# A change to a kernel

A Trainium2 kernel in raw Bass. Each change is traced through the code before it is run; then its result is given, and at the end why.

## The inputs

From the reference program:

~~~python
kernel_name = 'mk_seq_preln_d1_jaxref_r8_fcc31f'
_drawn_inputs = setup_inputs
def setup_inputs(seed: int=0):
    np.random.seed(seed)
    _w = jnp.asarray
    def _L0_attn_setup():
        import jax, jax.numpy as jnp
        import numpy as np
        B, T, C = (64, 32, 128)
        N_HEAD, HEAD_SIZE, KV_RANK = (16, 64, 128)
        BLOCK_SIZE = 32
        key = jax.random.key(seed)
        ks = jax.random.split(key, 5)
        HD = N_HEAD * HEAD_SIZE
        def init(k, shape):
            fan_in = shape[0]
            bound = 1.0 / np.sqrt(fan_in)
            return jax.random.uniform(k, shape, jnp.float32, -bound, bound)
        return {'x': jax.random.normal(ks[0], (B, T, C), jnp.float32), 'w_kv_down': init(ks[1], (C, KV_RANK)), 'w_kv_up': init(ks[2], (KV_RANK, 2 * HD)), 'w_q': init(ks[3], (C, HD)), 'w_out': init(ks[4], (HD, C))}
    _L0_attn_in = _L0_attn_setup()
    def _L0_ffn_setup():
        import jax, jax.numpy as jnp
        import numpy as np
        D_MODEL = 128
        HIDDEN = 512
        NUM_EXPERTS = 8
        TOP_K = 2
        DEPTH = 12
        DEPTH_SCALE = 1.0 / np.sqrt(DEPTH)
        key = jax.random.key(seed)
        k_x, k_r, k_g, k_u, k_d = jax.random.split(key, 5)
        s_in = 1.0 / np.sqrt(D_MODEL)
        s_hid = 1.0 / np.sqrt(HIDDEN)
        return {'x': jax.random.normal(k_x, (2, 256, D_MODEL), dtype=jnp.float32), 'Wr': jax.random.normal(k_r, (D_MODEL, NUM_EXPERTS), dtype=jnp.float32) * s_in, 'Wg': jax.random.normal(k_g, (NUM_EXPERTS, D_MODEL, HIDDEN), dtype=jnp.float32) * s_in, 'Wu': jax.random.normal(k_u, (NUM_EXPERTS, D_MODEL, HIDDEN), dtype=jnp.float32) * s_in, 'Wd': jax.random.normal(k_d, (NUM_EXPERTS, HIDDEN, D_MODEL), dtype=jnp.float32) * s_hid}
    _L0_ffn_in = _L0_ffn_setup()
    _d = {'L0_attn_x': _L0_attn_in['x'], 'L0_attn_w_kv_down': _L0_attn_in['w_kv_down'], 'L0_attn_w_kv_up': _L0_attn_in['w_kv_up'], 'L0_attn_w_q': _L0_attn_in['w_q'], 'L0_attn_w_out': _L0_attn_in['w_out'], 'L0_ffn_Wr': _L0_ffn_in['Wr'], 'L0_ffn_Wg': _L0_ffn_in['Wg'], 'L0_ffn_Wu': _L0_ffn_in['Wu'], 'L0_ffn_Wd': _L0_ffn_in['Wd']}
    _x0 = _d['L0_attn_x']
    _d['L0_attn_x'] = jax.random.normal(jax.random.fold_in(jax.random.key(seed), 1), (8, 512, 128), dtype=_x0.dtype)
    del _x0
    return _d
def setup_inputs(seed=0):
    import zlib
    import numpy as np
    out = dict(_drawn_inputs(seed))
    spreads = {}
    factors = {'L0_attn_w_q': 6.597}
    for name, (base, spread) in spreads.items():
        noise = np.random.default_rng([zlib.crc32(name.encode()), seed]).standard_normal(out[name].shape)
        drawn = base * np.exp(spread * noise) if base else spread * noise
        out[name] = jnp.asarray(drawn.astype(out[name].dtype))
    for name, factor in factors.items():
        out[name] = (out[name] * factor).astype(out[name].dtype)
    return out
~~~

## The kernel

This version passes the check below. Parts that the changes do not touch are left out, as marked.

~~~python
from contextlib import ExitStack
import numpy as np
import concourse.bass as bass
from concourse import mybir
F32 = mybir.dt.float32
F32R = mybir.dt.float32r
BF16 = mybir.dt.bfloat16
I32 = mybir.dt.int32
U32 = mybir.dt.uint32
ALU = mybir.AluOpType
ACT = mybir.ActivationFunctionType
AX = mybir.AxisListType
P = 128
B, T, C = 8, 512, 128
NT = T // P
NH, HD = 16, 64
NP = NH // 2
R = 128
NTOK = B * T
TILES = NTOK // P
RING = 4
E, HID, K = 8, 512, 2
HC = HID // P
STEPS = B * NP
REGION = NTOK
XB = 4
FILLS = NP
ORDER = [1, 0, 2, 3]
POS = {i: k for k, i in enumerate(ORDER)}
ROW = C + 2
PAIR = 2 * P
SLOTS = (NTOK * K + E * (P - 1)) // P
COUNTED = B - 2
WIDE = 17
BROAD = 2 * WIDE
ALL = WIDE + SLOTS - BROAD
SPOTS = 2 * RING
assert COUNTED * T * K - E * (PAIR - 1) > (WIDE - 1) * PAIR
SCALE = HD ** -0.5
DEPTH_SCALE = 12 ** -0.5
EPS = 1e-5
MASKED = -1e30
# ... lines 43 to 48 stand in the diff
        eng.wait_ge(sem, count)
def first_slot(t):
    return 2 * t if t < WIDE else t + WIDE
def tile_of(j):
    return j // 2 if j < BROAD else j - WIDE
def slots_of(t):
    return range(first_slot(t), first_slot(t + 1))
def landings(j):
    return 16 * (j // RING + 1) if j >= 0 else 0
def layer(nc, x, w_down, w_up, w_q, w_out, Wr, Wg, Wu, Wd, out):
    ctx = ExitStack()
    with ctx:
        def sb(name, shape, dt=F32):
            return ctx.enter_context(nc.sbuf_tensor(name, shape, dt))
        def sem(name):
            return ctx.enter_context(nc.semaphore(name))
        rows_dram = nc.dram_tensor("routed_rows", [E * REGION + P, ROW], F32).ap()
        X = sb("X", [P, TILES, C])
        XT = sb("XT", [P, 2, NTOK], F32R)
        Wb = sb("Wb", [P, E, 1024], F32R)
        Wo_sb = sb("Wo_sb", [P, 2, NP, C], F32R)
        W_ffn = sb("W_ffn", [P, E, 2 * HID])
        W_dn = sb("W_dn", [P, E, HC, C])
        prob = sb("prob", [P, 2 * 1280])
        PT = sb("PT", [P, 2, NT, NT, P])
        qk_sb = sb("qk_sb", [P, 2, 2, T], F32R)
        v_sb = sb("v_sb", [P, 2, NT, T])
# ... lines 76 to 101 left out
        dest = sb("dest", [P, K, NT])
# ... lines 103 to 108 left out
        gap = sb("gap", [P, NT])
        gap_exp = sb("gap_exp", [P, NT])
        weight = sb("weight", [P, K, NT])
# ... lines 112 to 135 left out
        up_lo = XT[:, :, :].rearrange("p a n -> p (a n)").rearrange("p (e n) -> p e n", e=E)
        X_flat = X[:, :, :].rearrange("p a n -> p (a n)")
        x_in_tile = [X_flat[:, q * 2 * ROW:(q + 1) * 2 * ROW].rearrange("p (a r) -> p a r", a=2) for q in range(RING)]
        past, jumps = (X_flat[0:1, o:o + SLOTS * (E - 1)].rearrange("p (j e) -> p j e", e=E - 1) for o in (3 * T, 4 * T))
        xT_tile = [xT_sb[:, q, :, :] for q in range(2)]
        xT_plain = X_flat[:, 2 * ROW * RING:2 * ROW * RING + PAIR]
        w_plain = X_flat[:, 2 * ROW * RING + PAIR:2 * ROW * RING + PAIR + 2 * HID]
        half_up = [qk_sb[:, q, :, :].rearrange("p a (b n) -> p a b n", b=2) for q in range(2)]
        up_halves = [w.rearrange("p e (b h n) -> p e h b n", b=2, h=2) for w in (up_hi, up_lo)]
        ffn_halves = W_ffn[:, :, :].rearrange("p e (b h n) -> p e h b n", b=2, h=2)
        silu_sb = [prob[:, q * T:(q + 1) * T] for q in range(2)]
        h_sb = [prob[:, (2 + q) * T:(3 + q) * T] for q in range(2)]
        hT_sb = [PT[:, a, 0, :, :].rearrange("p i q -> p (i q)") for a in range(2)]
        eo_sb = [o[:, q * C:(q + 1) * C] for o in (prob[:, 4 * T:5 * T], v_sb[:, 0, 0, :]) for q in range(RING)]
        w_up_sb = W_ffn[:, 0:2, :].rearrange("p a n -> p (a n)")
        w_q_sb = W_ffn[:, 2, :]
        w_down_sb = W_ffn[:, 4, 0:R]
        Wq, Wk, Wv = ([Wb[:, a, :] for a in blocks] for blocks in ((2, 3), (6, 7), (0, 4)))
        low_ps = ctx.enter_context(nc.psum_tensor("low_ps", [P, 2 * T], F32))
        mid_ps = ctx.enter_context(nc.psum_tensor("mid_ps", [P, 2 * T], F32))
        top_ps = ctx.enter_context(nc.psum_tensor("top_ps", [P, 2 * T], F32))
        out_ps = ctx.enter_context(nc.psum_tensor("out_ps", [P, T], F32))
        post_ps = ctx.enter_context(nc.psum_tensor("post_ps", [P, T], F32))
        y_ps = low_ps[:, T:2 * T]
        g_ps = [top_ps[:, 0:T], top_ps[:, T:2 * T]]
        u_ps = [mid_ps[:, 0:T], mid_ps[:, T:2 * T]]
# ... lines 162 to 167 stand in the diff
        SPLIT_LO = {STEPS - 20: [1], STEPS - 12: [5]}
        PLAIN, DIRECT = 2, 4
        SPLIT_ORDER = [1, 5, 0, 4, 2, 6, 3, 7]
        def scores_at(i, h):
            ps, o = [(mid_ps, 384), (low_ps, 0), (mid_ps, 0), (top_ps, 0)][i]
            return ps[:, h * T + o:h * T + o + P * (i + 1)]
        def p_pair(i):
            o = P * i * (i + 1)
            return prob[:, o:o + 2 * P * (i + 1)].rearrange("p (h k) -> p h k", h=2)
        def p_at(i, h):
            o = 128 * i * (i + 1) + h * 128 * (i + 1)
            return prob[:, o:o + 128 * (i + 1)]
        def pt_ps(i):
            w = P * (i + 1)
            if i < 2:
                ps, o = (mid_ps, T) if i == 0 else (low_ps, 0)
                return ps[:, o:o + 2 * w].rearrange("p (h j q) -> p h j q", h=2, q=P)
            ps = {2: low_ps, 3: top_ps}[i]
            return ps[:, :].rearrange("p (h n) -> p h n", h=2)[:, :, 0:w].rearrange("p h (j q) -> p h j q", q=P)
        def pt_sb(i):
            return PT[:, :, 0:i + 1, i, :]
        H = T // 2
        def first_xT(half):
            return low_ps[:, half * T:half * T + H]
        def first_qk(half, a):
            return mid_ps[:, a * T:a * T + H] if half == 0 else (top_ps[:, T:T + H], post_ps[:, 0:H])[a]
# ... lines 194 to 197 left out
        S = {n: sem(n) for n in (
# ... lines 199 to 205 left out
            "logits_ready", "routing", "chosen_done", "gap_done", "gap_exp_done", "ranks_ready", "rows_done", "rows_written", "rows_late", "dest_done", "base_set",
            "wr_in", "zero_tile", "ffn_up_in", "ffn_down_in", "table_done", "tabling", "split_hi", "split_lo",
# ... lines 208 to 211 left out
        def _(sp):
# ... lines 213 to 217 left out
            def load_q(name, o, end):
                sp.dma_start(w_q_sb[:, o:end], w_q[:, o:end]).then_inc(w_in[name], 16)
# ... lines 220 to 267 left out
        def _(pool):
# ... lines 269 to 272 left out
            nc.gpsimd.memset(base_e[:, :], float(np.e))
# ... lines 274 to 291 left out
            def pre_rstd(b):
                seen(pool, S["aggr_a"], NT * b + NT)
                nc.gpsimd.tensor_tensor(rstd_a[:, :], mv_a[:, :, 1], eps[:, :], ALU.add).then_inc(S["rstd_a"], 1)
# ... lines 295 to 300 left out
            nc.gpsimd.tensor_copy(dest[:, :, :].rearrange("p k t -> p (k t)"), const_i[:, 0:K * NT]).then_inc(consts, 1)
# ... lines 302 to 310 left out
            def pre_norm(b):
                seen(pool, S["rstd_a"], 2 * b + 2)
                for t in range(NT):
                    nc.gpsimd.tensor_scalar(xn_sb[t], X[:, NT * b + t, :],
                                            mv_a[:, t, 0:1], rstd_a[:, t:t + 1], ALU.subtract, ALU.mult).then_inc(S["xn_done"], 1)
            def post_xn2(b):
# ... lines 317 to 319 left out
                for t in range(NT):
                    nc.gpsimd.tensor_scalar(routed[:, 0, t, 0:C], X[:, NT * b + t, :],
                                            mv[:, t, 0:1], rstd[:, t:t + 1], ALU.subtract, ALU.mult).then_inc(S["xn2_done"], 1)
            def norm(n, i):
                seen(pool, S["inv_done"], NT * n + POS[i] + 1)
                nc.gpsimd.tensor_tensor(p_pair(i), p_pair(i),
                                        row_inv[:, i, :].unsqueeze(2).to_broadcast([P, 2, P * (i + 1)]),
                                        ALU.mult).then_inc(S["norm_done"], 1)
            def post_rstd(b):
                seen(pool, S["stats2"], 8 * b + 8)
                nc.gpsimd.tensor_tensor(rstd[:, 0:NT], mv[:, 0:NT, 1], eps[:, :], ALU.add).then_inc(S["rstd2"], 1)
                seen(pool, S["rstd2"], 2 * b + 1)
                nc.gpsimd.tensor_tensor(rstd[:, 0:NT], rstd[:, 0:NT], power[:, 0:NT], ALU.pow).then_inc(S["rstd2"], 1)
            def post_scatter(b, first, end):
                if first == 0:
                    seen(pool, S["rows_done"], 2 * b + 2)
                    nc.gpsimd.tensor_tensor(gate_p[:, :], eps[:, 0:1], eps[:, 0:1], ALU.add)
# ... lines 337 to 342 left out
            def post_gap(b):
                seen(pool, S["gap_done"], b + 1)
                nc.gpsimd.tensor_tensor(gap_exp[:, :], base_e[:, :], gap[:, :], ALU.pow).then_inc(S["gap_exp_done"], 1)
# ... lines 346 to 358 left out
            def step(n, k, pre=None, post=None, fills=False):
                for i in ORDER:
                    norm(n, i)
                if pre is not None and k == 2:
                    pre_rstd(pre)
                    pre_norm(pre)
                if post is not None and k == 3:
# ... lines 366 to 369 left out
                if post is not None and k in SCATTERS:
# ... lines 371 to 383 left out
            def scatter_slot(j, landing=None):
# ... lines 385 to 391 left out
                nc.gpsimd.indirect_dma_start(
                    out=out, out_offset=bass.IndirectOffsetOnAxis(ap=meta_row[:, spot:spot + 1], axis=0),
                    in_=eo_sb[spot], in_offset=None, bounds_check=NTOK + RING * P - 1, oob_is_err=True,
                    compute_op=ALU.add).then_inc(S[f"eo_out{q}"], 16)
# ... lines 396 to 411 left out
        def _(act):
            act.dma_start(w_up_sb[:, 0:P], w_up[:, 0:P]).then_inc(w_in["k_first"], 16)
            act.dma_start(w_q_sb[:, 0:P], w_q[:, 0:P]).then_inc(w_in["q_first"], 16)
            act.wait_ge(S["wdT_ready"], 1)
            nc.scalar.activation(wdT[:, :], post_ps[:, 0:P], ACT.Copy).then_inc(S["wdT_copied"], 1)
            def w_hi(W, half, ps=None):
                if ps is None:
                    act.wait_ge(w_in[f"q{half}"], 16)
                    ps = w_q_sb[:, half * T:(half + 1) * T]
# ... lines 421 to 424 left out
            def first_weights_hi():
# ... lines 426 to 428 left out
                nc.scalar.activation(Wq[0][:, 0:P], w_q_sb[:, 0:P], ACT.Copy).then_inc(S["whi_first"], 1)
# ... lines 430 to 432 left out
            def rest_q_hi():
                act.wait_ge(w_in["q0"], 16)
                nc.scalar.activation(Wq[0][:, P:T], w_q_sb[:, P:T], ACT.Copy).then_inc(S["whi_done"], 1)
# ... lines 436 to 453 left out
            def y_copy(n):
                seen(act, S["y_ready"], n + 1)
                nc.scalar.activation(y_sb[:, :], y_ps, ACT.Copy).then_inc(S["y_copied"], 1)
# ... lines 457 to 459 left out
            def exp_head(n, i, h):
                seen(act, S["max_done"], 8 * n + 2 * POS[i] + h + 1)
                nc.scalar.activation(p_at(i, h), p_at(i, h), ACT.Exp, bias=neg_max[:, i, h:h + 1], scale=-1.0,
# ... lines 463 to 469 left out
            def step(n, k, cur=True, nxt=True, pre=None, post=None, v=True):
# ... lines 471 to 476 left out
                y_copy(n - 1)
# ... lines 478 to 481 left out
                if pre is not None and k == 3:
                    pre_hi(pre)
                if post is not None and k == 4:
                    post_xn2T(post)
                if post is not None and k == 6:
                    post_gap(post)
                    post_second(post)
                if post is not None and k == 7:
                    post_columns(post)
                if n == STEPS - 1:
# ... lines 492 to 494 left out
                if n == STEPS - 3:
# ... lines 496 to 499 left out
                    post_out(n // NP - 1)
                if cur:
                    t3_copy(n)
            def split_hi(e):
                act.wait_ge(S["ffn_up_in"], 32 * E)
                if e in (0, 4):
                    act.wait_ge(S["v_ready"], B * NP)
                if e in (2, 3, 6, 7):
                    act.wait_ge(S["qk_ready"], 2 * STEPS)
                nc.scalar.activation(up_hi[:, e, :], W_ffn[:, e, :], ACT.Copy).then_inc(S["split_hi"], 1)
            def post_out(b):
                seen(act, S["out_ready"], NP * (b + 1))
                seen(act, S["logits_ready"], b)
                nc.scalar.activation(outT[:, :], out_ps[:, :], ACT.Copy).then_inc(S["outT_copied"], 1)
            def post_xn2T(b):
                seen(act, S["xn2T_ready"], b + 1)
                nc.scalar.activation(xn2T[:, :], post_bank(b), ACT.Copy).then_inc(S["xn2T_copied"], 1)
            def post_second(b):
                seen(act, S["xn2_done"], 4 * b + 4)
                seen(act, S["rows_written"], 16 * (K * NT * min(b, COUNTED) + FILLS + 1))
                seen(act, S["rows_late"], 16 * K * NT * (b - COUNTED))
                nc.scalar.activation(routed[:, 1, :, 0:C], routed[:, 0, :, 0:C], ACT.Copy).then_inc(S["rows_copied"], 1)
            def post_columns(b):
                seen(act, S["rows_copied"], b + 1)
                seen(act, S["dest_done"], b + 1)
                nc.scalar.activation(routed[:, :, :, C + 1], dest[:, :, :], ACT.Copy).then_inc(S["rows_done"], 1)
                seen(act, S["routing"], ROUTING * (b + 1))
# ... lines 527 to 533 stand in the diff
            exps(0, 0)
            exps(0, 2)
            act.wait_ge(S["kv_ready"], 2)
            w_hi(Wv, 0, post_ps[:, :])
            exps(0, 3)
            qk_hi(1)
            act.wait_ge(S["kv_ready"], 3)
            w_hi(Wv, 1, post_ps[:, :])
            act.wait_ge(wo_in, 16)
            nc.scalar.activation(Wo_sb[:, 0, :, :], Wo_in, ACT.Copy).then_inc(S["wo_hi"], 1)
            for bank, t in step0:
                v_copy(t, 0, t, bank)
            t3_copy(0)
            act.wait_ge(S["kv_ready"], 4)
            w_hi(Wk, 1, post_ps[:, :])
            w_hi(Wq, 1)
            for k in range(1, NP + 1):
                step(k, k, pre=1)
            for m in range(1, B - 1):
                for k in range(1, NP + 1):
                    step(NP * m + k, k, pre=m + 1, post=m - 1)
            def plain_weights():
                act.wait_ge(S["table_done"], 1)
                e = nc.scalar.value_load(table[0:1, 0, 0:1], min_val=0, max_val=E - 1)
                nc.scalar.activation(w_plain, W_ffn[:, bass.ds(e, 1), :].rearrange("p e n -> p (e n)"), ACT.Copy).then_inc(S["w_plain"], 1)
            def plain_xT():
                seen(act, S["x_tile_T"], 1)
                nc.scalar.activation(xT_plain, post_ps[:, 0:PAIR], ACT.Copy).then_inc(S["x_plain"], 1)
            def unit_hi(j):
                e = nc.scalar.value_load(table[0:1, 0, bass.ds(first_slot(tile_of(j)), 1)], min_val=0, max_val=E - 1)
                seen(act, S["s_ready"], NT * STEPS)
                nc.scalar.activation(half_up[j % 2][:, 0, :, :], ffn_halves[:, bass.ds(e, 1), j % 2, :, :].rearrange("p e b n -> p (e b) n"),
                                     ACT.Copy).then_inc(S["unit_hi"], 1)
            def unit_copy(j):
                e = nc.scalar.snap(nc.scalar.value_load(table[0:1, 0, bass.ds(first_slot(tile_of(j)), 1)], min_val=0, max_val=E - 1))
                if j == DIRECT:
                    act.wait_ge(S["split_lo"], E)
# ... lines 571 to 584 left out
            def tile_hT(j):
                i = j - BROAD
                seen(act, S["hT_ready"], i + 1)
                seen(act, S["eo_ready"], i - 1)
                nc.scalar.activation(hT_sb[i % 2][:, :], out_ps[:, :], ACT.Copy).then_inc(S["hT_copied"], 1)
            def turn(j):
                t = tile_of(j)
                if j == slots_of(t)[-1] and t + 1 < ALL:
                    tile_xT(t + 1)
                if PLAIN <= j + 1 < DIRECT:
                    unit_hi(j + 1)
                elif DIRECT <= j + 1 < BROAD:
                    unit_copy(j + 1)
                if j > BROAD:
                    tile_hT(j - 1)
                if j < SLOTS:
                    tile_silu(j)
            def late(j):
                if j == 0:
                    post_out(B - 1)
                    split_hi(7)
                if j == 4:
                    post_xn2T(B - 1)
                    post_second(B - 1)
                if j == 13:
                    post_columns(B - 1)
# ... lines 611 to 618 stand in the diff
        @block.vector
        def _(dve):
            nc.vector.memset(idle_bf[:, :], 0.0).then_inc(S["idle_set"], 1)
            dve.wait_ge(consts, 5)
            def pre_stats(b):
                dve.wait_ge(x_in[b], 16)
                for t in range(NT):
                    nc.vector.bn_stats(stats_a[:, t, :], X[:, NT * b + t, :])\
                        .then_inc(S["stats_a"], 1)
                seen(dve, S["stats_a"], NT * b + NT)
                for t in range(NT):
                    nc.vector.bn_aggr(mv_a[:, t, :], stats_a[:, t, :]).then_inc(S["aggr_a"], 1)
            def pre_norm(b):
                seen(dve, S["rstd_a"], 2 * b + 2)
                for t in range(NT):
                    nc.vector.tensor_scalar(xn_sb[t], X[:, NT * b + t, :],
                                            mv_a[:, t, 0:1], rstd_a[:, t:t + 1], ALU.subtract, ALU.mult).then_inc(S["xn_done"], 1)
            def pre_lo(b):
                seen(dve, S["xThi_done"], b + 1)
                o = slice(b * T, (b + 1) * T)
                nc.vector.tensor_tensor(XT[:, 1, o], post_ps[:, :], XT[:, 0, o].bitcast(F32), ALU.subtract).then_inc(S["xTlo_done"], 1)
            pre_stats(0)
            def w_lo(W, half, count, ps):
                dve.wait_ge(S["whi_done"], count)
                o = slice(half * T, (half + 1) * T)
                nc.vector.tensor_tensor(W[1][:, o], ps, W[0][:, o].bitcast(F32), ALU.subtract).then_inc(S["wlo_done"], 1)
            def first_weights_lo():
# ... lines 646 to 648 left out
                nc.vector.tensor_tensor(Wq[1][:, 0:P], w_q_sb[:, 0:P], Wq[0][:, 0:P].bitcast(F32), ALU.subtract).then_inc(S["wlo_first"], 1)
# ... lines 650 to 652 left out
            def rest_q_lo():
                dve.wait_ge(S["whi_done"], 2)
                nc.vector.tensor_tensor(Wq[1][:, P:T], w_q_sb[:, P:T], Wq[0][:, P:T].bitcast(F32), ALU.subtract).then_inc(S["wlo_done"], 1)
# ... lines 656 to 674 left out
            def max_head(n, i, h):
# ... lines 676 to 679 left out
                nc.vector.tensor_tensor_reduce(out=p_at(i, h), in0=scores_at(i, h), in1=mask[:, T - w:T],
                                               scale=-SCALE, scalar=BIG, op0=ALU.add, op1=ALU.min,
                                               accum_out=neg_max[:, i, h:h + 1]).then_inc(S["max_done"], 1)
            def inv(n, i):
                seen(dve, S["exp_done"], 8 * n + 2 * POS[i] + 2)
                nc.vector.reciprocal(row_inv[:, i, :], row_sum[:, i, :]).then_inc(S["inv_done"], 1)
            def t_copy(n, i):
                seen(dve, S[f"t{i}_ready"], n + 1)
                nc.vector.tensor_copy(pt_sb(i), pt_ps(i)).then_inc(S[f"t{i}_copied"], 1)
            def y_lo(n):
                seen(dve, S["y_copied"], n + 1)
                seen(dve, S["out_ready"], n)
                nc.vector.tensor_tensor(y_parts[1], y_ps.rearrange("p (a n) -> p a n", a=2), y_parts[0].bitcast(F32),
                                        ALU.subtract).then_inc(S["y_lo_done"], 1)
            def qk_lo(n):
                for a in range(2):
                    seen(dve, S["qkhi_done"], 2 * n + a + 1)
                    nc.vector.tensor_tensor(qk_sb[:, 1, a, :], mid_ps[:, a * T:(a + 1) * T], qk_sb[:, 0, a, :].bitcast(F32),
                                            ALU.subtract).then_inc(S["qklo_done"], 1)
            def step(n, k, cur=True, nxt=True, pre=None, post=None):
                if cur:
                    maxes(n, 1)
                    maxes(n, 0)
                    max_head(n, 2, 0)
                    inv(n, 1)
                    max_head(n, 2, 1)
                    max_head(n, 3, 0)
                    inv(n, 0)
                    max_head(n, 3, 1)
# ... lines 709 to 718 stand in the diff
                if cur:
                    inv(n, 3)
                    t_copy(n, 1)
                if n == STEPS - 1:
                    split_lo(0)
                if nxt:
                    qk_lo(n + 1)
                if cur:
                    t_copy(n, 2)
                    t_copy(n, 0)
                for e in SPLIT_LO.get(n, []):
# ... lines 730 to 735 stand in the diff
                    post_stats(post)
                if pre is not None and k == 3:
                    pre_lo(pre)
                if post is not None and k == 5:
                    post_choose(post)
                    post_chosen(post)
                if post is not None and k == 6:
                    post_rows(post)
                table_early(n)
            tabled = [0]
            def tab(ins):
                tabled[0] += 1
                ins.then_inc(S["tabling"], 1)
                dve.wait_ge(S["tabling"], tabled[0])
            def running_sum(of):
                for k, (a, b) in enumerate(((of, ends[:, 0, :]), (ends[:, 0, :], ends[:, 1, :]), (ends[:, 1, :], ends[:, 0, :]))):
                    tab(nc.vector.tensor_tensor(b[:, 4:4 + E], a[:, 4:4 + E], a[:, 4 - 2 ** k:4 + E - 2 ** k], ALU.add))
            def count_rows():
                tab(nc.vector.scalar_tensor_tensor(count[:, :], expert_id[0:1, 0, :], float(-REGION), base[0:1, :], ALU.mult, ALU.add))
            def count_tiles(to):
                tab(nc.vector.tensor_scalar(count_i[:, :], count[:, :], float(P - 1), None, ALU.add))
                tab(nc.vector.tensor_single_scalar(count_i[:, :], count_i[:, :], 7, op=ALU.arith_shift_right))
                tab(nc.vector.tensor_copy(to, count_i[:, :]))
            def count_pairs(to):
                tab(nc.vector.tensor_copy(count_i[:, :], count[:, :]))
                tab(nc.vector.tensor_single_scalar(count_i[:, :], count_i[:, :], 8, op=ALU.arith_shift_right))
                tab(nc.vector.tensor_copy(to, count_i[:, :]))
                tab(nc.vector.tensor_scalar(to, to, 2.0, None, ALU.mult))
            def pass_experts(first, end):
# ... lines 765 to 767 left out
                tab(nc.vector.tensor_tensor(jumps[:, first:end, :], past[:, first:end, :],
                                            jump[:, 0:E - 1].unsqueeze(1).to_broadcast(shape), ALU.mult))
            def place_slots(first, end):
                tab(nc.vector.tensor_reduce(table_f[:, 0, first:end], past[:, first:end, :], AX.X, ALU.add))
                tab(nc.vector.tensor_reduce(table_f[:, 1, first:end], jumps[:, first:end, :], AX.X, ALU.add))
                tab(nc.vector.scalar_tensor_tensor(table_f[:, 1, first:end], slot_id[0:1, 0:end - first], float(P), table_f[:, 1, first:end],
                                                   ALU.mult, ALU.add))
            def order_slots(first, end):
                tab(nc.vector.memset(table_f[:, 2, first:first + 1], 1.0))
                tab(nc.vector.tensor_tensor(table_f[:, 2, first + 1:end], table_f[:, 0, first + 1:end], table_f[:, 0, first:end - 1], ALU.not_equal))
                tab(nc.vector.scalar_tensor_tensor(table_f[:, 2, first:end], table_f[:, 2, first:end], 16.0, landed[:, first + 3:end + 3],
                                                   ALU.mult, ALU.add))
                tab(nc.vector.tensor_scalar(table_f[:, 2, first:end], table_f[:, 2, first:end], 16.0, None, ALU.max))
                nc.vector.tensor_copy(table[:, :, first:end], table_f[:, :, first:end]).then_inc(S["table_done"], 1)
            def table_early(n):
                if n == STEPS - 9:
                    count_rows()
                    count_pairs(tiles_of[:, 0, 4:4 + E])
                if n == STEPS - 8:
                    running_sum(tiles_of[:, 0, :])
                    tab(nc.vector.tensor_scalar(jump[:, :], tiles_of[:, 0, 4:4 + E], float(-P), float(REGION), ALU.mult, ALU.add))
                if n == STEPS - 7:
                    dve.wait_ge(S["x_out"], 16 * COUNTED)
                    pass_experts(0, BROAD)
                    tab(nc.vector.tensor_scalar(done[:, 0, 1:1 + E], ends[:, 0, 4:4 + E], float(BROAD), None, ALU.min))
                    tab(nc.vector.tensor_tensor(done[:, 1, 0:E], done[:, 0, 1:1 + E], done[:, 0, 0:E], ALU.subtract))
                if n == STEPS - 5:
                    place_slots(0, BROAD)
                if n == STEPS - 4:
                    order_slots(0, BROAD)
            def table_late(k):
# ... lines 799 to 805 left out
                if k == 2:
                    tab(nc.vector.tensor_tensor(jump[:, 0:E - 1], done[:, 1, 1:E], tiles_of[:, 1, 4:3 + E], ALU.subtract))
                    tab(nc.vector.tensor_scalar(jump[:, 0:E - 1], jump[:, 0:E - 1], float(P), float(REGION), ALU.mult, ALU.add))
# ... lines 809 to 811 left out
                if k == 4:
                    tab(nc.vector.tensor_scalar(jump[:, E - 1:E], done[:, 1, 0:1], float(P), None, ALU.mult))
                    tab(nc.vector.tensor_scalar(table_f[:, 1, first:end], table_f[:, 1, first:end], jump[:, E - 1:E], float(E * REGION),
                                                ALU.add, ALU.min))
                if k == 5:
                    order_slots(first, end)
            def split_lo(e):
                dve.wait_ge(S["split_hi"], SPLIT_ORDER.index(e) + 1)
                nc.vector.tensor_tensor(up_lo[:, e, :], W_ffn[:, e, :], up_hi[:, e, :].bitcast(F32), ALU.subtract)\
                    .then_inc(S["split_lo"], 1)
            def post_x2(b):
                seen(dve, S["outT_ready"], b + 1)
                xs = X[:, 4 * b:4 * b + 4, :].rearrange("p a c -> p (a c)")
                nc.vector.tensor_tensor(xs, post_bank(b), xs, ALU.add).then_inc(S["x2_done"], 1)
            def post_stats(b):
                seen(dve, S["x2_done"], b + 1)
                for t in range(NT):
                    nc.vector.bn_stats(stats[:, t, :], X[:, 4 * b + t, :])\
                        .then_inc(S["stats2"], 1)
            def post_xn2(b):
                seen(dve, S["rstd2"], 2 * b + 2)
                seen(dve, S["rows_written"], 16 * (K * NT * min(b, COUNTED) + FILLS + 1))
                seen(dve, S["rows_late"], 16 * K * NT * (b - COUNTED))
                for t in range(NT):
                    nc.vector.tensor_scalar(routed[:, 0, t, 0:C], X[:, NT * b + t, :],
                                            mv[:, t, 0:1], rstd[:, t:t + 1], ALU.subtract, ALU.mult).then_inc(S["xn2_done"], 1)
            def post_aggr(b):
                seen(dve, S["stats2"], 8 * b + 4)
                for t in range(NT):
                    nc.vector.bn_aggr(mv[:, t, :], stats[:, t, :]).then_inc(S["stats2"], 1)
            def made(b, k):
# ... lines 843 to 854 stand in the diff
                    sig(nc.vector.max_index(top_i[:, t, :], top[:, t, :], logit[:, t, :]))
            def post_chosen(b):
                made(b, 9)
                sig(nc.vector.tensor_copy(top_f[:, :, :], top_i[:, :, 0:K]))
                made(b, 10)
                for k in range(K):
                    sig(nc.vector.tensor_tensor(chosen[:, k, :, :], expert_id[:, :, :],
                                                top_f[:, :, k].unsqueeze(2).to_broadcast([P, NT, E]), ALU.is_equal))
                made(b, 12)
                nc.vector.tensor_tensor(chosen_bf[:, :, :], chosen[:, 0, :, :], chosen[:, 1, :, :], ALU.add)\
# ... lines 865 to 870 stand in the diff
                made(b, 13)
                sig(nc.vector.tensor_tensor(base[:, :], ps[:, TOTAL_COL:TOTAL_COL + E], base[:, :], ALU.add))
                for k in range(K):
                    sig(nc.vector.tensor_tensor(picked[:, k, :, :], chosen[:, k, :, :], pos[:, :, :], ALU.mult))
                made(b, 16)
                sig(nc.vector.tensor_reduce(row_f[:, :, :], picked[:, :, :, :], AX.X, ALU.add))
                made(b, 17)
# ... lines 878 to 891 stand in the diff
            maxes(0, 0)
            maxes(0, 2)
            inv(0, 1)
            maxes(0, 3)
            inv(0, 0)
            inv(0, 2)
            w_lo(Wv, 0, 3, post_ps[:, :])
            t_copy(0, 1)
            inv(0, 3)
            qk_lo(1)
            w_lo(Wv, 1, 4, post_ps[:, :])
            t_copy(0, 2)
            dve.wait_ge(S["wo_hi"], 1)
            nc.vector.tensor_tensor(Wo_sb[:, 1, :, :], Wo_in, Wo_sb[:, 0, :, :].bitcast(F32), ALU.subtract)\
                .then_inc(S["wo_lo"], 1)
            t_copy(0, 0)
            dve.wait_ge(consts, 18)
            nc.vector.memset(tiles_of[:, :, :], 0.0).then_inc(S["base_set"], 1)
            nc.vector.memset(ends[:, :, :], 0.0).then_inc(S["base_set"], 1)
            nc.vector.memset(done[:, :, :], 0.0).then_inc(S["base_set"], 1)
            nc.vector.tensor_scalar(base[:, :], expert_id[:, 0, :], float(REGION), None, ALU.mult).then_inc(S["base_set"], 1)
            dve.wait_ge(S["base_set"], 4)
            for k in range(1, NP + 1):
                step(k, k, pre=1)
            for m in range(1, B - 1):
                for k in range(1, NP + 1):
# ... lines 918 to 928 left out
            def tile_meta(t):
# ... lines 930 to 935 left out
                nc.vector.scalar_tensor_tensor(meta_row[:, spot:spot + n], x_in_tile[t % RING][:, 0:n, C + 1], float(FAR), pad_row[:, q:q + n],
                                               ALU.add, ALU.min).then_inc(S["meta_done"], 1)
            def tile_h(j):
                seen(dve, S["silu_done"], j + 1)
                seen(dve, S["u_ready"], j + 1)
                seen(dve, S["down_ready"], min(j - 1, BROAD))
                seen(dve, S["hT_ready"], j - 1 - BROAD)
                nc.vector.tensor_tensor(h_sb[j % 2], u_ps[j % 2], silu_sb[j % 2], ALU.mult).then_inc(S["h_done"], 1)
            def tile_eo(t):
                if t < WIDE:
                    seen(dve, S["down_ready"], 2 * t + 2)
                    ps = eo_ps[t % 2]
                else:
                    seen(dve, S["eo_ready"], t - WIDE + 1)
                    ps = eo_ps[0]
                seen(dve, S["meta_done"], 2 * (t + 1))
                for r, j in enumerate(slots_of(t)):
                    spot = j % SPOTS
                    nc.vector.tensor_scalar(eo_sb[spot], ps[:, r * C:(r + 1) * C], meta_w[:, spot:spot + 1], None, ALU.mult).then_inc(S["eo_done"], 1)
            def turn(j):
                t = tile_of(j)
                if j == slots_of(t)[-1] and t + 1 < ALL:
                    tile_xT(t + 1)
                if PLAIN <= j + 1 < DIRECT:
                    unit_lo(j + 1)
                if j < SLOTS:
                    tile_h(j)
                if j == first_slot(t):
                    if t:
                        tile_eo(t - 1)
# ... lines 966 to 982 stand in the diff
                if j == 9:
                    post_rows(B - 1)
                if 10 <= j < 16:
                    table_late(j - 10)
                if j == 12:
# ... lines 988 to 996 stand in the diff
                late(j)
        @block.tensor
        def _(pe):
            def idle(ps, n):
                for _ in range(n):
                    nc.tensor.matmul(ps[:, 0:T], idle_bf[:, 0:P], idle_bf[:, :], start=True, stop=True)
            pe.wait_ge(S["idle_set"], 1)
            idle(out_ps, 5)
            pe.wait_ge(consts, 5)
            pe.wait_ge(w_in["down"], 16)
            nc.tensor.transpose(post_ps[:, 0:P], w_down_sb, ident[:, :]).then_inc(S["wdT_ready"], 1)
            idle(out_ps, 3)
            pe.wait_ge(S["wdT_copied"], 1)
            def fold(name, ps, o):
                pe.wait_ge(w_in[name], 16)
                nc.tensor.matmul(ps, wdT[:, :], w_up_sb[:, o:o + T], start=True, stop=True).then_inc(S["kv_ready"], 1)
            def passes(dst, ws, vs, start, stop, **kw):
                nc.tensor.matmul(dst, ws[0], vs[0], start=start, stop=False, **kw)
                nc.tensor.matmul(dst, ws[1], vs[0], start=False, stop=False, **kw)
                return nc.tensor.matmul(dst, ws[0], vs[1], start=False, stop=stop, **kw)
            def pre_T(b, x2):
                seen(pe, S["xn_done"], NT * b + NT)
                seen(pe, S["x2_done"], x2)
                seen(pe, S["routing"], ROUTING * (b - 3) + 14)
                for t in range(NT):
                    last = nc.tensor.transpose(post_ps[:, :][:, t * P:(t + 1) * P], xn_sb[t], ident[:, :])
                last.then_inc(S["xT_ready"], 1)
            def project(n, pair, b):
# ... lines 1025 to 1029 left out
                for a, W in enumerate((Wq, Wk)):
# ... lines 1031 to 1058 left out
            def transposes(n, i):
                seen(pe, S["norm_done"], NT * n + POS[i] + 1)
                if i == 2:
                    seen(pe, S["t1_copied"], n + 1)
                if i == 0:
                    seen(pe, S["qklo_done"], 2 * min(n + 2, STEPS))
                    seen(pe, S["v_copied"], NT if n == 0 else 0)
                for h in range(2):
                    for j in range(i + 1):
                        last = nc.tensor.transpose(pt_ps(i)[:, h, j, :], p_at(i, h)[:, j * P:(j + 1) * P], ident[:, :])
                last.then_inc(S[f"t{i}_ready"], 1)
            def values(n, pair, cur):
                if cur:
                    seen(pe, S["max_done"], 8 * (n + 1) + 2)
                for i in range(NT if not cur else 0):
                    seen(pe, S[f"t{i}_copied"], n + 1)
                half, o = pair // NT, pair % NT * P
                for j in range(NT):
                    for h in range(2):
                        last = nc.tensor.matmul(y_ps[h * HD:(h + 1) * HD, j * P:T], v_sb[:, half, j, o + h * HD:o + (h + 1) * HD],
                                                PT[:, h, j, j:NT, :].rearrange("p i q -> p (i q)"), start=(j == 0), stop=(j == NT - 1))
                last.then_inc(S["y_ready"], 1)
            def project_out(n, pair):
                seen(pe, S["y_lo_done"], n + 1)
                if pair == 0:
                    seen(pe, S["outT_copied"], n // NP)
                for k, (w, part) in enumerate(((0, 0), (1, 0), (0, 1))):
                    last = nc.tensor.matmul(out_ps[:, :].rearrange("p (a n) -> p a n", a=2), Wo_sb[:, w, pair, :], y_parts[part],
                                            start=(pair + k == 0), stop=(pair == NP - 1 and k == 2), skip_group_check=True)
                last.then_inc(S["out_ready"], 1)
# ... lines 1089 to 1095 stand in the diff
            def step(m, k, cur=True, nxt=True, pre=None, post=None, v=True):
                n = NP * m + k
                if cur:
                    for i in ORDER:
                        scores(n, i)
                values(n - 1, (k - 1) % NP, cur)
                if cur:
                    transposes(n, 1)
                if nxt:
                    project(n + 1, (k + 1) % NP, m + (k + 1) // NP)
                if post is not None:
                    if k == 4:
                        post_xn2T(post, pre)
                    if k == 6:
                        post_ranks(post)
                    if k == 1:
                        post_out(post)
                if pre is not None and k == 3:
                    pre_T(pre, m)
                project_out(n - 1, (k - 1) % NP)
                if n == STEPS - 1:
                    pe.wait_ge(S["table_done"], 1)
                    seen(pe, S["routing"], ROUTING * (B - 2) + 14)
                    tile_xT(0)
                if cur:
                    transposes(n, 2)
                if v:
# ... lines 1123 to 1126 left out
                if post is not None and k == 4:
# ... lines 1128 to 1130 left out
            def post_xn2T(b, pre=None):
                seen(pe, S["xn2_done"], 4 * b + 4)
                seen(pe, S["x2_done"], b + 1)
                if b == B - 2:
                    seen(pe, S["routing"], ROUTING * (b - 1) + 14)
                if pre is not None:
                    seen(pe, S["xTlo_done"], pre + 1)
                for t in range(NT):
                    last = nc.tensor.transpose(post_bank(b)[:, t * P:(t + 1) * P], routed[:, 0, t, 0:C], ident[:, :])
                last.then_inc(S["xn2T_ready"], 1)
            def post_logits(b):
                pe.wait_ge(S["wr_in"], 16)
                seen(pe, S["xn2T_copied"], b + 1)
                for t in range(NT):
                    last = nc.tensor.matmul(post_bank(b)[:, t * E:(t + 1) * E], xn2T[:, t * P:(t + 1) * P], Wr_sb[:, :],
                                            start=True, stop=True)
                last.then_inc(S["logits_ready"], 1)
            def post_ranks(b):
                seen(pe, S["chosen_done"], b + 1)
                ranks = post_bank(b)[:, RANK_COL:RANK_COL + (NT + 1) * E].rearrange("p (t e) -> p t e", e=E)
# ... lines 1151 to 1155 left out
                last.then_inc(S["ranks_ready"], 1)
# ... lines 1157 to 1168 left out
            for half, (rows, ready) in enumerate((("xTlo_first", "qk_ready_first"), ("xTlo_done", "qk_ready"))):
                pe.wait_ge(S[rows], 1)
                for a, W in enumerate((Wq, Wk)):
# ... lines 1172 to 1303 left out
            values(STEPS - 1, NP - 1, False)
            tile_g(0)
            project_out(STEPS - 1, NP - 1)
# ... lines 1307 to 1326 left out
~~~

## The check

Each version is built for the chip and then run in the instruction-level simulator with its race detector on. The run must end, and the outputs must be finite and agree with the reference within bounds. A version can fail by a data race, a semaphore race, a deadlock, NaN or inf, wrong values, a read of memory that it has not written, or a refusal by the build. The simulator fills memory that was never written with NaN and refuses most reads of bytes that still belong to an earlier tile.

## Change 1, to the kernel above

~~~diff
--- before.py
+++ after.py
@@ -43,6 +43,7 @@
 BIG = 3e38
 RANK_COL = 64
 TOTAL_COL = RANK_COL + NT * E
+GAP_COL = 128
 FAR = 2 * NTOK
 def seen(eng, sem, count):
     if not isinstance(count, int) or count > 0:
@@ -162,6 +163,8 @@
         eo_ps = [low_ps[:, 0:2 * C], out_ps[:, 0:2 * C]]
         def post_bank(b):
             return post_ps[:, :] if b < B - 1 else y_ps
+        def gap_exp_of(b):
+            return post_bank(b)[:, GAP_COL:GAP_COL + NT] if b < B - 1 else gap_exp[:, :]
         ROUTING = 21
         SCATTERS = {7: (0, 2), 8: (2, 4), 1: (4, 6), 4: (6, 8)}
         SPLIT_HI = {STEPS - 22: [1], STEPS - 14: [5], STEPS - 3: [0], STEPS - 2: [4, 2], STEPS - 1: [6]}
@@ -527,7 +530,8 @@
                 nc.scalar.activation(routed[:, :, :, C], weight[:, :, :], ACT.Copy).then_inc(S["rows_done"], 1)
             def post_gap(b):
                 seen(act, S["gap_done"], b + 1)
-                nc.scalar.activation(gap_exp[:, :], gap[:, :], ACT.Exp).then_inc(S["gap_exp_done"], 1)
+                seen(act, S["ranks_ready"], b + 1)
+                nc.scalar.activation(gap_exp_of(b), gap[:, :], ACT.Exp).then_inc(S["gap_exp_done"], 1)
             first_qk_hi()
             step0 = [(t % 2, t) for t in range(NT)]
             exps(0, 1)
@@ -611,8 +615,8 @@
             for k in range(1, NP):
                 step(NP * (B - 1) + k, k, nxt=k < NP - 1, post=B - 2, v=k < 5)
             split_hi(3)
+            y_copy(STEPS - 1)
             nc.scalar.activation(gap_exp[:, 0:1], eps[:, 0:1], ACT.Silu)
-            y_copy(STEPS - 1)
             for j in range(SLOTS + 1):
                 turn(j)
                 late(j)
@@ -709,10 +713,10 @@
                     inv(n, 2)
                 if post is not None and k == 2:
                     post_x2(post)
-                if n == 2:
-                    w_lo(Wq, 1, 6, w_q_sb[:, T:2 * T])
                 if post is not None and k == 3:
                     post_aggr(post)
+                if post is not None and k == 5:
+                    post_top(post)
                 if post is not None and k == 7:
                     post_weights(post)
                 y_lo(n - 1)
@@ -730,6 +734,8 @@
                     split_lo(e)
                 if n == 1:
                     w_lo(Wk, 1, 5, post_ps[:, :])
+                if n == 2:
+                    w_lo(Wq, 1, 6, w_q_sb[:, T:2 * T])
                 if pre is not None and k == 1:
                     pre_stats(pre)
                 if post is not None and k == 2:
@@ -843,12 +849,13 @@
                 seen(dve, S["routing"], ROUTING * b + k)
             def sig(ins):
                 ins.then_inc(S["routing"], 1)
-            def post_choose(b):
+            def post_top(b):
                 seen(dve, S["logits_ready"], b + 1)
                 ps = post_bank(b)
                 sig(nc.vector.tensor_copy(logit[:, :, :].rearrange("p t e -> p (t e)"), ps[:, 0:NT * E]))
                 for t in range(NT):
                     sig(nc.vector.max(top[:, t, :], ps[:, t * E:(t + 1) * E]))
+            def post_choose(b):
                 made(b, 5)
                 nc.vector.tensor_tensor(gap[:, :], top[:, :, 1], top[:, :, 0], ALU.subtract).then_inc(S["gap_done"], 1)
                 for t in range(NT):
@@ -865,6 +872,7 @@
                     .then_inc(S["chosen_done"], 1)
             def post_rows(b):
                 seen(dve, S["ranks_ready"], b + 1)
+                seen(dve, S["gap_exp_done"], b + 1 if b < B - 1 else 0)
                 ps = post_bank(b)
                 sig(nc.vector.tensor_tensor(pos[:, :, :], ps[:, RANK_COL:RANK_COL + NT * E].rearrange("p (t e) -> p t e", e=E),
                                             base[:, :].unsqueeze(1).to_broadcast([P, NT, E]), ALU.add))
@@ -878,14 +886,15 @@
                 seen(dve, S["rows_written"], 16 * (K * NT * min(b, COUNTED) + FILLS + 1))
                 seen(dve, S["rows_late"], 16 * K * NT * (b - COUNTED))
                 sig(nc.vector.tensor_copy(row_i[:, :, :], row_f[:, :, :]))
+                seen(dve, S["rows_done"], 2 * b)
+                nc.vector.tensor_scalar(dest[:, :, :], dest[:, :, :], float(T), None, ALU.add).then_inc(S["dest_done"], 1)
             def post_weights(b):
-                nc.vector.tensor_scalar(dest[:, :, :], dest[:, :, :], float(T), None, ALU.add).then_inc(S["dest_done"], 1)
                 seen(dve, S["gap_exp_done"], b + 1)
-                sig(nc.vector.tensor_scalar(weight[:, 1, :], gap_exp[:, :], 1.0, 1 / DEPTH_SCALE, ALU.add, ALU.mult))
+                sig(nc.vector.tensor_scalar(weight[:, 1, :], gap_exp_of(b), 1.0, 1 / DEPTH_SCALE, ALU.add, ALU.mult))
                 made(b, 19)
                 sig(nc.vector.reciprocal(weight[:, 0, :], weight[:, 1, :]))
                 made(b, 20)
-                sig(nc.vector.tensor_tensor(weight[:, 1, :], gap_exp[:, :], weight[:, 0, :], ALU.mult))
+                sig(nc.vector.tensor_tensor(weight[:, 1, :], gap_exp_of(b), weight[:, 0, :], ALU.mult))
             first_qk_lo()
             maxes(0, 1)
             rest_q_lo()
@@ -966,17 +975,16 @@
                 if j < SLOTS and j == slots_of(t)[-1]:
                     tile_meta(t)
             def late(j):
-                if j == 0:
-                    split_lo(3)
                 if j == 1:
                     post_x2(B - 1)
+                    split_lo(7)
+                if j == 2:
                     post_stats(B - 1)
                     post_aggr(B - 1)
-                if j == 2:
-                    split_lo(7)
                 if j == 3:
                     post_xn2(B - 1)
                 if j == 6:
+                    post_top(B - 1)
                     post_choose(B - 1)
                 if j == 7:
                     post_chosen(B - 1)
@@ -988,9 +996,10 @@
                     post_weights(B - 1)
             for k in range(1, NP):
                 step(NP * (B - 1) + k, k, nxt=k < NP - 1, post=B - 2)
-            split_lo(4)
+            for e in (4, 2):
+                split_lo(e)
             y_lo(STEPS - 1)
-            for e in (2, 6):
+            for e in (6, 3):
                 split_lo(e)
             for j in range(SLOTS + 1):
                 turn(j)
@@ -1089,7 +1098,7 @@
             def post_out(b):
                 seen(pe, S["outT_copied"], b + 1)
                 if b < B - 1:
-                    seen(pe, S["routing"], ROUTING * (b - 1) + 14)
+                    seen(pe, S["routing"], ROUTING * b)
                 for t in range(NT):
                     last = nc.tensor.transpose(post_bank(b)[:, t * P:(t + 1) * P], outT[:, t * P:(t + 1) * P], ident[:, :])
                 last.then_inc(S["outT_ready"], 1)
~~~

### Trace

**Step 1. The hunks in order.**
- `GAP_COL = 128`, a column offset in a PSUM bank.
- `gap_exp_of(b)`: four columns of `post_bank(b)` (that is `post_ps`) for b < 7, SBUF `gap_exp` for b = 7.
- ACT `post_gap`: waits also on `ranks_ready` and writes `gap_exp_of(b)`.
- ACT tail: `y_copy(STEPS - 1)` now precedes the dummy Silu into `gap_exp[:, 0:1]`.
- DVE step: `w_lo(Wq, 1, 6, ...)` moves later within step 2; `post_top` is called at k == 5 before `y_lo`.
- `post_choose` is split: logit copy and maxes go to `post_top`, the rest stays.
- `post_rows`: new wait on `gap_exp_done` (b < 7); it takes over the `dest` add, behind `rows_done` 2b.
- `post_weights`: reads `gap_exp_of(b)`.
- DVE late: `split_lo(3)` leaves j = 0, `split_lo(7)` moves from 2 to 1, stats and aggr from 1 to 2, `post_top` joins at 6. DVE tail: 4, 2, `y_lo`, 6, 3.
- PE `post_out`: waits `ROUTING * b` instead of `ROUTING * (b - 1) + 14`.

**Step 2. Columns and operand rules.** Logits use columns 0 to 31, ranks and totals 64 to 103, the gap 128 to 131, all inside one 512-column bank. ACT writes F32 to PSUM, which is legal. DVE's last operation, `gap_exp_of(b), weight[:, 0, :]`, has a single PSUM input; the PSUM page of the Trainium skill allows at most one. Pool's own `post_gap` still writes `gap_exp[:, :]`, in SBUF. ACT's `late` has no `post_gap` call, so b = 7 must come from Pool; the calling Pool line is left out, but the name it writes matches `gap_exp_of(7)`.

**Step 3. Can ACT's write at k = 6 share the bank with another engine?** The PSUM page warns that any two engines in one bank and quadrant collide, whatever the columns. Before the write, DVE has read logits in `post_top`. `gap_done` comes from a later DVE operation behind `made(b, 5)`, so those reads are over. PE's last write there is `post_ranks`, covered by `seen(act, S["ranks_ready"], b + 1)`. DVE's next bank read is in `post_rows`, now behind `gap_exp_done` b + 1. All three neighbours are ordered.

**Step 4. Who overwrites columns 128 to 131 after that?** `post_weights(b)` reads them at k = 7, ending with routing signal 21(b + 1). The next PE write in the bank is `post_out(b + 1)` at k = 1. For b + 1 = 1 it waits 21, for 3 it waits 63, for 6 it waits 126: in each case everything through the previous block's weights. For `routing`, `pre_T` at k = 3 waits only on an older count, but it follows `post_out` on PE and so inherits its wait. In block 7, `post_xn2T(6)` also follows `post_out(6)`.

**Step 5. Is the last block covered?** At n = 63 PE runs `tile_xT(0)` into `post_ps`, whose first 256 columns `plain_xT` later reads, so column 128 is hit. Its printed wait is `ROUTING * (B - 2) + 14` = 140, reached in `post_rows(6)` at n = 62. `post_weights(6)` reads the bank at n = 63 with signals 145 to 147. On that wait alone the read is exposed.

Other waits before it on PE: `project_out(62)` is issued just ahead and has `seen(pe, S["y_lo_done"], n + 1)` = 63. That increment is `y_lo(62)`, which DVE issues in step 63 after `post_weights(6)`. VectorE's queue is strict FIFO per the PSUM page, and a next DVE operation starts only after the pipe empties or, unheld, close to it. The preceding reader has consumed its four columns before the larger y_lo completes. The transposes thus come after the read. This is an indirect closure, but it holds on every schedule.

**Step 6. Signal counts.** `post_top` gives 1 + 4 = 5, `max_index` reaches 9, `top_f` 10, chosen 12, pos 13, base 14, picked 16, `row_f` 17, `row_i` 18, weights 19, 20, 21. `made(b, 5)`, `made(b, 19)` and `made(b, 20)` still agree. The split adds no signal.

**Step 7. New waits as cycles.** ACT at step 6 waits for `ranks_ready`. PE reaches `post_ranks` after scores, values, `transposes(n, 1)` and `project`; `t3_copy(n)`, which ACT issues afterwards, serves a later PE transpose. `chosen_done` comes from DVE's step 5. DVE's `post_rows` wait stands at the end of step 6, after all its copies. The ACT lines ahead of `post_gap` and the waits in `project` are partly left out; nothing printed ties them backwards.

`post_top` at step 5 waits `logits_ready` before `y_lo(n - 1)`. The logits call sits under PE's k == 4 condition at the end of step 4, and needs ACT's `post_xn2T` of step 4. Neither needs DVE's step 5. `post_out(b)` waits for DVE work two steps older, so no loop appears.

**Step 8. The `dest` move.** Could ACT still be reading `dest` or `weight` of block b - 1? `rows_done` 2b counts both ACT column copies of earlier blocks, and the first of them waited for `dest_done`, which also orders DVE's previous in-place write. For b = 0 the initial Pool copy precedes `dve.wait_ge(consts, 18)`. The producer of count 2b is `post_columns(b - 1)` at the previous k = 7, hence reachable. For b = 7 it is 14, supplied at n = 63.

**Step 9. `gap_exp` and Silu.** ACT's dummy write to `gap_exp[:, 0:1]` might meet Pool's write for b = 7. Pool needs `gap_done` 8, which needs logits of block 7, which need ACT's `post_xn2T(B - 1)` in `late(4)`, after Silu. DVE no longer reads the SBUF copy for b < 7. The column is rewritten in full before DVE's read.

**Step 10. `w_lo(Wq, 1)`.** It stays after `w_lo(Wk, 1)` of step 1, so `wlo_done` increments keep their sequence. Half 1 of Wq is first needed for pair 4, projected in PE step 3; the exact wait is in left-out lines.

**Step 11. Splits.** Hi order is 1, 5, 0, 4, 2, 6, 3, 7. DVE now runs 1, 5, 0, 4, 2, `y_lo(63)`, 6, 3, 7, each waiting its index plus one. `split_lo(3)` overwrites `XT[:, 0, 3072:4096]`, the last batches' activations. Its wait for 7 hi splits includes those behind `v_ready` 64 and `qk_ready` 128, so the readers are done. ACT issues `split_hi(3)` before `y_copy(63)`, so neither side blocks. `split_lo(7)` at j = 1 needs `split_hi(7)` from ACT's late 0. `unit_copy(4)` waits `split_lo` 8, met by then.

**Step 12. Late statistics.** `x2` at j = 1, stats and aggr at 2, `post_xn2` at 3 behind `rstd2` 16. Pool's late position is left out. DVE turns up to 2 need only early gathers, and no scatter result, with eight `eo_sb` spots.

**Step 13. Weighing.** No printed line gives a certain fault. The riskiest new access is DVE's read of `post_ps` columns 128 to 131 in `post_weights(6)` against `tile_xT(0)`; it is closed by `project_out`'s wait on `y_lo_done`. Should the forecast be wrong, a data race there, or a hidden bank user, would be the likeliest cause. The forecast is a pass.

Verdict before the run: it passes the check (chance of passing: 85 in 100).

### Result

The version passed the check. It also gave the right result on a Trainium2 chip.

## Why change 1 passed

A near version failed with a data race:

~~~text
PsumBankConflict: PSUM bank conflict (core 0): Activation WRITE(post_ps) and the earlier PE WRITE(post_ps) both use PSUM bank 7, partitions 0-31, and nothing orders them: the earlier instruction is PE instruction #996 and engine Activation is only synchronized with PE instructions through #991.
Prior Instruction I-11015 :  PE Matmult out=[dt.float32@post_ps_set+96:[[512, 128], [1, 8]]] in=[dt.bfloat16@chosen_bf_set+24:[[32, 128], [1, 8]], dt.bfloat16@ones_bf_set:[[128, 128], [1, 128]]] start_tensor_calc=False stop_tensor_calc=True tile_size=(128, 128) tile_position=(0, 0)  update:S[ranks_ready]++1
[cut]
~~~

From that version to this one:

~~~diff
--- before.py
+++ after.py
@@ -531,4 +531,5 @@
             def post_gap(b):
                 seen(act, S["gap_done"], b + 1)
+                seen(act, S["ranks_ready"], b + 1)
                 nc.scalar.activation(gap_exp_of(b), gap[:, :], ACT.Exp).then_inc(S["gap_exp_done"], 1)
             first_qk_hi()
@@ -872,4 +873,5 @@
             def post_rows(b):
                 seen(dve, S["ranks_ready"], b + 1)
+                seen(dve, S["gap_exp_done"], b + 1 if b < B - 1 else 0)
                 ps = post_bank(b)
                 sig(nc.vector.tensor_tensor(pos[:, :, :], ps[:, RANK_COL:RANK_COL + NT * E].rearrange("p (t e) -> p t e", e=E),
@@ -1097,5 +1099,5 @@
                 seen(pe, S["outT_copied"], b + 1)
                 if b < B - 1:
-                    seen(pe, S["routing"], ROUTING * (b - 1) + 14)
+                    seen(pe, S["routing"], ROUTING * b)
                 for t in range(NT):
                     last = nc.tensor.transpose(post_bank(b)[:, t * P:(t + 1) * P], outT[:, t * P:(t + 1) * P], ident[:, :])
~~~

The easiest place to break was ACT's new `gap_exp_of(b)` write, in `post_ps` for b < 7. PE writes logits, then ranks, into that bank, and DVE reads it. The PSUM page's rule decides: different engines must be kept apart by bank and quadrant, not by column, so columns 128 to 131 are not safe merely because ranks and totals use 64 to 103.

`seen(act, S["ranks_ready"], b + 1)` keeps it right. `gap_done` follows DVE's logit reads but says nothing about `post_ranks`, which PE runs after `chosen_done`. The near version lacked the ranks wait. Its message names Activation WRITE(`post_ps`) against a PE matmul on `post_ps_set+96`, the totals columns, in bank 7. That matmul carries `update:S[ranks_ready]++1`, PE #996, while Activation was synchronized only through #991. The added wait names exactly that increment.

The next user is DVE in `post_rows`. `ranks_ready` alone would let its bank reads run beside ACT's write. `seen(dve, S["gap_exp_done"], b + 1 if b < B - 1 else 0)` orders them. Leaving out only that line was not run; a conflict there is likely. Block 7 uses SBUF `gap_exp`, so its count of 0 fits.

The trace in hindsight. Step 3 decided it: it applied the bank and quadrant rule and closed PE's `post_ranks` and DVE's `post_rows` with the two printed waits. The counts hold on recount: 21 routing signals per block, 140 for `tile_xT(0)`, weights at 145 to 147, `y_lo_done` 63. Step 5's closure through `y_lo(62)`, issued after `post_weights(6)`, is sound.

Steps 2, 7, 10 and 12 leaned on left-out lines: the Pool call for block 7, ACT's lines before `post_gap` and the logits call, the Wq wait, and the late gathers. The pass settles those doubts for the simulator, and the correct chip result agrees.

To carry over. When a small result moves from SBUF into spare columns of a shared PSUM bank, check the new access against every other engine's use of that bank and quadrant, before and after it, and find a wait that covers each neighbour's completion, directly or indirectly.
